# A change to a kernel

A Trainium2 kernel in raw Bass. Each change is traced through the code before it is run; then its result is given, and at the end why.

## The inputs

From the reference program:

~~~python
kernel_name = 'mk_vit_tower_d1_tok_img512_r4_a38f97'
~~~

The reference program's inputs, by name, type and shape:

~~~text
x: float32 [128, 64, 64, 3]
L0_tok_conv_w: float32 [16, 16, 15, 128]
L0_tok_conv_b: float32 [128]
L0_tok_gamma: float32 [128]
L0_tok_beta: float32 [128]
L0_tok_dense_w: float32 [128, 128]
L0_tok_dense_b: float32 [128]
L0_attn_wq: float32 [128, 128]
L0_attn_bq: float32 [128]
L0_attn_wk: float32 [128, 128]
L0_attn_bk: float32 [128]
L0_attn_wv: float32 [128, 128]
L0_attn_bv: float32 [128]
L0_attn_wg: float32 [128, 128]
L0_attn_bg: float32 [128]
L0_ffn_gate_w: float32 [64, 128]
L0_ffn_w1: float32 [64, 128, 64]
L0_ffn_w3: float32 [64, 128, 64]
L0_ffn_w2: float32 [64, 64, 128]
L0_ffn_sw1: float32 [128, 128]
L0_ffn_sw3: float32 [128, 128]
L0_ffn_sw2: float32 [128, 128]
~~~

## The kernel

This version passes the check below. Parts that the changes do not touch are left out, as marked.

~~~python
from contextlib import ExitStack
import numpy as np
import concourse.bass as bass
from concourse import mybir
F32 = mybir.dt.float32
BF16 = mybir.dt.bfloat16
I32 = mybir.dt.int32
U32 = mybir.dt.uint32
ALU = mybir.AluOpType
ACT = mybir.ActivationFunctionType
AX = mybir.AxisListType
P = 128
IMAGES, SIDE, CH = 128, 64, 3
PATCH = 16
GRID = SIDE // PATCH
T = GRID * GRID
TOKENS = IMAGES * T
NT = TOKENS // P
TG = 4
NG = NT // TG
GN = TG * P
TS = 2
NS = NT // TS
GB = IMAGES // NG
KP = PATCH * PATCH * CH
NCH = KP // P
NL = 3
HC = NCH // NL
EDGE = PATCH * CH
HEADS = 8
HD = P // HEADS
QM = 4
BP = 32
TB = 64
NTB = P // TB
AVC = QM * TB
NE = 64
TOPK = 2
CAP = 256
HID = 64
BLK = 128
EG = 4
NEG = NE // EG
NOV = 32
NWL = 4
WEX = NE // NWL
LN_TOK, LN = 1e-3, 1e-5
ROUTE_SCALE = 2.5
SLOTS = NE * CAP + NOV * BLK
DROP = SLOTS
ROWS = SLOTS + P
assert NE * CAP + TOKENS * TOPK <= DROP and CAP % P == 0
assert (TOKENS * TOPK) // (BLK + 1) < NOV
def constants():
    ident = np.eye(P, dtype=np.float32)
    center = ident - np.float32(1.0 / P)
    gam = (1.0 - 2.0 ** (-5.0 - np.arange(HEADS, dtype=np.float32))).astype(np.float32)
    j, i = np.arange(P)[:, None], np.arange(P)[None, :]
    keep = (j // T == i // T) & (j >= i)
    full = np.zeros((P, HEADS, P), np.float32)
    for h in range(HEADS):
        full[:, h] = np.where(keep, gam[h] ** np.maximum(j - i, 0).astype(np.float32), 0.0)
    decay = np.concatenate([full[c:c + TB, :, c:c + TB] for c in range(0, P, TB)])
    decay *= np.float32(HD ** -0.5)
    before = (j < i).astype(np.float32)
# ... lines 66 to 70 left out
NC_DECAY = HEADS * TB
NC_CONST = 3 * P + 2 * NE + QM + NC_DECAY
def tower(nc, xp, xe, wp, we, sq, w13, w2, vecs, rows, cst, out):
    ctx = ExitStack()
    with ctx:
        def sb(name, shape, dt=F32):
            return ctx.enter_context(nc.sbuf_tensor(name, shape, dt))
        def sem(name):
            return ctx.enter_context(nc.semaphore(name))
        buf = nc.dram_tensor("expert_rows", (ROWS, P), F32, kind="Internal").ap()
        C = sb("C", [P, NC_CONST])
# ... lines 82 to 88 left out
        V = sb("V", [P, 5])
        conv_b, gamma, beta, bq, bk = (V[:, n:n + 1] for n in range(5))
        R = sb("R", [P, 3 * P])
        vg_bias, dense_bias = R[:, 0:2 * P], R[:, 2 * P:3 * P]
        SQ = sb("SQ", [P, 8 * P + NE])
# ... lines 94 to 96 left out
        EW = sb("EW", [P, 2, NE, P])
        late_half = EW[:, 1].rearrange("p e n -> p (e n)")
        WP = late_half[:, 0:NCH * 5 * P].rearrange("p (l s c d) -> p l s c d", l=NL, s=5, c=HC)
        W = sb("W", [P, NCH, P])
        WE = sb("WE", [2 * EDGE, 2, P])
        gdw = sb("gdw", [P, P])
        WD = sb("WD", [P, P])
# ... lines 104 to 106 left out
        before = sb("before", [P, P], BF16)
# ... lines 108 to 113 left out
        FILLR = 16
        fill = late_half[:, NCH * 5 * P:NCH * 5 * P + FILLR * P].rearrange("p (r d) -> p r d", r=FILLR)
        XR = 8
        X = sb("X", [P, 2, NCH, GN])
        XE = sb("XE", [2 * EDGE, 2, 2, GN])
# ... lines 119 to 122 left out
        EPS, VE = sb("EPS", [P, 3]), sb("VE", [P, 3])
        stats = sb("stats", [P, 3, 6])
        MV = sb("MV", [P, 2, 3, 2])
        RS = sb("RS", [P, 2, 3])
        NM = sb("NM", [P, 2, 3])
# ... lines 128 to 130 left out
        vg = sb("vg", [P, 4, 2 * P])
        ST = sb("ST", [P, 2, HEADS, TB])
        go = sb("go", [P, P])
        xrow = sb("xrow", [P, XR, P])
        pw = sb("pw", [P, NT, TOPK])
        th = sb("th", [P, 2, NE])
        top = sb("top", [P, NT, 8])
        topi = sb("topi", [P, NT, 8], U32)
        OH = sb("OH", [P, 4, TOPK, NE], BF16)
        acc = sb("acc", [P, 3, TOPK, NE], BF16)
        ssum = sb("ssum", [P, NT, 1])
        srec = sb("srec", [P, NT, 1])
        mpos = sb("mpos", [P, TOPK, NE])
        pos = sb("pos", [P, TOPK])
        over = sb("over", [P, NT, TOPK])
        limit = sb("limit", [P, TOPK])
        slots = sb("slots", [P, TOPK, NT], U32)
        NW = 6
        NY = 4
        xb = sb("xb", [P, NW + 1, EG, P])
        w13o = sb("w13o", [P, EG, P])
        w2o = sb("w2o", [P, EG, P])
        xbT = sb("xbT", [P, 2, EG, BLK])
        gs = sb("gs", [P, 2, EG * BLK])
        hT = sb("hT", [P, 2, EG, BLK])
        ys = sb("ys", [P, NY, EG, P])
        shg = sb("shg", [P, TS * P])
        shT = sb("shT", [P, TS, P])
        ovv = sb("ovv", [P, NE])
        ovw = sb("ovw", [P, NE])
        ovl = sb("ovl", [P, NOV])
        ovf = sb("ovf", [P, NOV])
        ovrow = sb("ovrow", [P, NOV], I32)
        ovexp = sb("ovexp", [P, NOV], I32)
        ovm = sb("ovm", [P, NOV])
        ova = sb("ova", [P, NOV])
        ovc = sb("ovc", [P, 8])
        ovs = sb("ovs", [P, 1])
        ovn = sb("ovn", [P, 1], I32)
        pr = X[:, :, :, :].rearrange("p a c n -> p (a c n)")[:, 0:NT * TOPK * P].rearrange(
            "p (t k d) -> p t k d", t=NT, k=TOPK)
        bank = [ctx.enter_context(nc.psum_tensor(f"bank{n}", [P, 512], F32)) for n in range(5)]
        S = ctx.enter_context(nc.psum_tensor("scores", [P, 2, 512], F32))
        bank += [S[:, 0], S[:, 1], ctx.enter_context(nc.psum_tensor("bank7", [P, 512], F32))]
        CONV, A, TR, QK, VG, S0, S1, O = bank
        XT = A, S1
        GU = bank[2:4]
        Y = bank[4:6]
        SH1, SH3 = CONV[:, 0:TS * P], CONV[:, TS * P:2 * TS * P]
        c_in, decay_in, v_in, r_in, sq_in, we_in = (sem(n) for n in (
            "c_in", "decay_in", "v_in", "r_in", "sq_in", "we_in"))
        wp_in = [sem(f"wp_in{n}") for n in range(NL)]
        x_in = [[sem(f"x_in{n}_{part}") for part in range(NL + 1)] for n in range(2)]
        filled_tile, filled = sem("filled_tile"), sem("filled")
        spare_filled, drop_filled = sem("spare_filled"), sem("drop_filled")
        ones_set = sem("ones_set")
        w_ready, wd_in_ready, wd_ps, wd_ready, cvec_ready, bqm_ready, before_ready = (sem(n) for n in (
            "w_ready", "wd_in_ready", "wd_ps", "wd_ready", "cvec_ready", "bqm_ready", "before_ready"))
        conv_ps, yT_ready = sem("conv_ps"), sem("yT_ready")
        y_ps, ystat, h_ready, hstat, rs_ready, nm_ready, bvg_ready = (sem(n) for n in (
            "y_ps", "ystat", "h_ready", "hstat", "rs_ready", "nm_ready", "bvg_ready"))
        xn_ready, turned, xT_ready = sem("xn_ready"), sem("turned"), sem("xT_ready")
        qk_ps, vg_ps, qk_ready, vg_ready, g_ready = (sem(n) for n in (
            "qk_ps", "vg_ps", "qk_ready", "vg_ready", "g_ready"))
        s_ps, st_ready, av_ps, av_read, h2stat, h2_ready = (sem(n) for n in (
            "s_ps", "st_ready", "av_ps", "av_read", "h2stat", "h2_ready"))
        xf_ready, lg_ps, th_ready, oh_ready = (sem(n) for n in (
            "xf_ready", "lg_ps", "th_ready", "oh_ready"))
        base_ready, acc_ready, pos_ps, pos_read, slot_ready = (sem(n) for n in (
# ... lines 200 to 203 left out
        xb_in = [sem(f"xb_in{n}") for n in range(NW + 1)]
        w13_in, w2_in = [sem(f"w13_in{n}") for n in range(NWL)], [sem(f"w2_in{n}") for n in range(NWL)]
        ow_in = sem("ow_in")
        xbT_ps, xbT_ready, gu_ps, gs_ready, hT_ready, ey_ps, ys_ready = (sem(n) for n in (
            "xbT_ps", "xbT_ready", "gu_ps", "gs_ready", "hT_ready", "ey_ps", "ys_ready"))
        put, put_over, put_late = [sem(f"put{n}") for n in range(NY)], sem("put_over"), sem("put_late")
        sh_ps, shg_ready, shT_ready, so_ps, so_ready = (sem(n) for n in (
            "sh_ps", "shg_ready", "shT_ready", "so_ps", "so_ready"))
        pr_in = [sem(f"pr_in{n}") for n in range(NS)]
        fin_ready, stored = sem("fin_ready"), sem("stored")
        block = ctx.enter_context(nc.Block())
        NB = NEG + 1
        OVER = NEG - NY
        def group(i):
            return i if i < OVER else i - 1
        def loaded(i):
            return (NW, EG) if i == OVER else (group(i) % NW, group(i) // NW + 1)
        def run_before(g):
            return g + 1 if g < OVER else g + 2
        def stores(i):
            return len(range(i % NY, min(i, OVER), NY))
        MORE = NOV // EG - 1
        LAST = NT + 5
        FIRST2, LAST2 = 1, NT + 3
        def turns(i):
            return min(max(i - FIRST2 + 1, 0), LAST2 - FIRST2 + 1)
        FILLS = NE * CAP // P // FILLR
        SPARES = NOV * BLK // P // FILLR
        PACE = 6
        assert FILLS * FILLR * P == NE * CAP and SPARES * FILLR * P == NOV * BLK
        def first_blocks(g):
            return buf[g * EG * CAP:(g + 1) * EG * CAP].rearrange("(e s) w -> s e w", e=EG)[0:BLK]
        @block.sync
        def _(sp):
            def load_group(g):
                if g >= 2:
                    sp.wait_ge(conv_ps, g - 1)
                for n in range(NL):
                    if g == 0:
                        sp.dma_start(WP[:, n], wp[n]).then_inc(wp_in[n], 16)
                    sp.dma_start(X[:, g % 2, n * HC:(n + 1) * HC], xp[g, :, n * HC:(n + 1) * HC]
                                 ).then_inc(x_in[g % 2][n], 16)
                sp.dma_start(XE[:, g % 2], xe[g]).then_inc(x_in[g % 2][NL], 16)
# ... lines 247 to 250 left out
            sp.dma_start(C[:, 0:NC_CONST - NC_DECAY], cst[:, 0:NC_CONST - NC_DECAY]).then_inc(c_in, 16)
            sp.dma_start(R[:, :], rows.partition_broadcast(P)).then_inc(r_in, 16)
            load_group(1)
            sp.dma_start(decay, cst[:, NC_CONST - NC_DECAY:]).then_inc(decay_in, 16)
            for part in range(NL + 1):
                sp.wait_ge(x_in[1][part], 16)
            sp.wait_ge(filled_tile, 1)
            sp.dma_start(buf[SLOTS:ROWS], fill[:, 0]).then_inc(drop_filled, 16)
            main = buf[0:NE * CAP].rearrange("(p r) w -> p r w", p=P)
            spare = buf[NE * CAP:SLOTS].rearrange("(p r) w -> p r w", p=P)
            for n in range(FILLS):
                if n == 1:
                    load_group(2)
                sp.dma_start(main[:, n * FILLR:(n + 1) * FILLR], fill[:, :, :]).then_inc(filled, 16)
            load_group(3)
            for n in range(SPARES):
                sp.wait_ge(y_ps, PACE + n)
                sp.dma_start(spare[:, n * FILLR:(n + 1) * FILLR], fill[:, :, :]).then_inc(spare_filled, 16)
            def load_weights():
                for n in range(NWL):
                    c = slice(n * WEX, (n + 1) * WEX)
                    sp.wait_ge(y_ps, PACE + SPARES + n)
                    sp.dma_start(EW[:, 0, c], w13[c].rearrange("e d n -> d e n")).then_inc(w13_in[n], 16)
                sp.wait_ge(w_ready, NL)
                sp.wait_ge(filled, 16 * FILLS)
                sp.wait_ge(spare_filled, 16 * SPARES)
                for n in range(NWL):
                    c = slice(n * WEX, (n + 1) * WEX)
                    sp.wait_ge(y_ps, PACE + SPARES + NWL + n)
                    sp.dma_start(EW[HID:P, 1, c], w2[c].rearrange("e d n -> d e n")).then_inc(w2_in[n], 16)
            def load_rows(g):
                if g >= NW:
                    sp.wait_ge(xbT_ps, run_before(g - NW))
                sp.dma_start(xb[:, g % NW], first_blocks(g)).then_inc(xb_in[g % NW], 16)
            def load_overflow(n, e):
                row = sp.value_load(ovrow[0:1, bass.ds(n * EG + e, 1)], min_val=0,
                                    max_val=NE * CAP + (NOV - 1) * BLK)
                sp.dma_start(xb[:, NW, e], buf[bass.ds(row, BLK), :]).then_inc(xb_in[NW], 16)
                exp = sp.value_load(ovexp[0:1, bass.ds(n * EG + e, 1)], min_val=0, max_val=NE - 1)
                sp.dma_start(w13o[:, e],
                             w13[bass.ds(exp, 1)].rearrange("e d n -> (e d) n")).then_inc(ow_in, 16)
                sp.dma_start(w2o[HID:P, e],
                             w2[bass.ds(exp, 1)].rearrange("e d n -> (e d) n")).then_inc(ow_in, 16)
            def store_overflow(n, q):
                z = q % NY if q < NB else 0
                sp.wait_ge(ys_ready, q + 1)
                for e in range(EG):
                    row = sp.value_load(ovrow[0:1, bass.ds(n * EG + e, 1)], min_val=0,
                                        max_val=NE * CAP + (NOV - 1) * BLK)
                    sp.dma_start(buf[bass.ds(row, BLK), :], ys[:, z, e]).then_inc(put_over, 16)
            load_weights()
            for n in range(XR):
                sp.wait_ge(sent[n], 16 * TOPK * (NT // XR))
            for q in range(NW):
                load_rows(q)
            sp.wait_ge(list_ready, 1)
            for g in range(NW, NEG):
                if (g - NW) % 2 == 0 and (g - NW) // 2 < EG:
                    load_overflow(0, (g - NW) // 2)
                load_rows(g)
            store_overflow(0, OVER)
            for q in range(OVER + 1, NB):
                sp.wait_ge(ys_ready, q + 1)
                sp.dma_start(first_blocks(group(q)), ys[:, q % NY]).then_inc(put_late, 16)
            more = sp.value_load(ovn[0:1, 0:1], min_val=0, max_val=NOV // EG - 1)
            for n in range(MORE):
                with sp.If(more > n):
                    sp.wait_ge(ey_ps, NB + n)
                    for e in range(EG):
                        load_overflow(n + 1, e)
                    store_overflow(n + 1, NB + n)
            ov = out.rearrange("(t p) d -> p t d", p=P)
            for p in range(NS):
                sp.wait_ge(fin_ready, p + 1)
                sp.dma_start(ov[:, p * TS:(p + 1) * TS], h[:, p * TS:(p + 1) * TS]).then_inc(stored, 16)
            sp.wait_ge(stored, 16 * NS)
        @block.tensor
        def _(pe):
            def conv(g, j):
# ... lines 330 to 335 left out
                if j == 0 and g >= 1:
                    pe.wait_ge(yT_ready, g)
                if j < NCH:
                    w, x = W[:, j], X[:, g % 2, j]
                else:
                    w, x = WE[:, j - NCH], XE[:, g % 2, j - NCH]
                mm = nc.tensor.matmul(CONV[:, :], w, x, start=(j == 0), stop=(j == NCH + 1))
                if j == NCH + 1:
                    mm.then_inc(conv_ps, 1)
            def embed(t):
                pe.wait_ge(yT_ready, t // TG + 1)
                if t >= 1:
                    pe.wait_ge(h_ready, t)
                y = yT[:, t // TG % 2, t % TG * P:(t % TG + 1) * P]
                nc.tensor.transpose(A[:, 0:P], y, ident)
                nc.tensor.matmul(A[:, P:2 * P], y, WD[:, :], start=True, stop=True).then_inc(y_ps, 1)
            def turn(i):
                a, f = 0 <= i - 1 < NT, 0 <= i - 4 < NT
# ... lines 354 to 357 left out
                if f:
                    pe.wait_ge(xf_ready, i - 3)
                    mm = nc.tensor.transpose(TR[:, 0:P], xrow[:, (i - 4) % XR], ident)
                if a:
                    pe.wait_ge(xn_ready, i)
                    mm = nc.tensor.transpose(TR[:, P:2 * P], xn[:, (i - 1) % 2], ident)
                mm.then_inc(turned, 1)
            def project(t):
                pe.wait_ge(xT_ready, turns(t + 1))
                if t >= 1:
                    pe.wait_ge(qk_ready, t)
                nc.tensor.matmul(QK[:, 0:P], wq, xnT[:, t % 2], start=True, stop=True)
                nc.tensor.matmul(QK[:, P:2 * P], wk, xnT[:, t % 2], start=True, stop=True).then_inc(qk_ps, 1)
                if t >= 1:
                    pe.wait_ge(vg_ready, t)
                    pe.wait_ge(g_ready, t)
                else:
                    pe.wait_ge(bvg_ready, 1)
                    pe.wait_ge(ones_set, 1)
                nc.tensor.matmul(VG[:, 0:2 * P], xnT[:, t % 2], wvg, start=True, stop=False)
                nc.tensor.matmul(VG[:, 0:2 * P], ones[0:3 * BP, :], bvg[0:3 * BP, :], start=False, stop=True
                                 ).then_inc(vg_ps, 1)
            def scores(t):
                pe.wait_ge(qk_ready, t + 1)
                if t >= 1:
                    pe.wait_ge(st_ready, t)
                    pe.wait_ge(av_read, t)
                for c in range(NTB):
                    for n in range(2):
                        rows, toks = slice(n * P // 2, (n + 1) * P // 2), slice(c * TB, (c + 1) * TB)
                        mm = nc.tensor.matmul(S[toks, n, 0:QM * TB], kT[rows, t % 2, toks], qm[rows, t % 2, :, toks],
                                              start=True, stop=True)
                mm.then_inc(s_ps, 1)
            def attend(t):
                pe.wait_ge(vg_ready, t + 1)
                pe.wait_ge(st_ready, t + 1)
                for hh in range(HEADS):
                    for c in range(NTB):
                        toks = slice(c * TB, (c + 1) * TB)
                        mm = nc.tensor.matmul(S[toks, c, AVC + hh * HD:AVC + (hh + 1) * HD], ST[toks, t % 2, hh],
                                              vg[toks, t % 4, hh * HD:(hh + 1) * HD], start=True, stop=True)
                mm.then_inc(av_ps, 1)
            def places(t):
                pe.wait_ge(oh_ready, t + 1)
                if t == 0:
                    pe.wait_ge(before_ready, 1)
                    pe.wait_ge(ones_set, 1)
                if t >= 1:
                    pe.wait_ge(acc_ready, t)
                    pe.wait_ge(pos_read, t)
                else:
                    pe.wait_ge(base_ready, 1)
                for k in range(TOPK):
                    nc.tensor.matmul(O[:, 0:NE], before[:, :], OH[:, t % 4, k], start=(k == 0), stop=False)
                for k in range(TOPK):
                    mm = nc.tensor.matmul(O[:, 0:NE], ones[:, :], acc[:, t % 3, k], start=False, stop=(k == TOPK - 1))
                mm.then_inc(pos_ps, 1)
            def logits(t):
                pe.wait_ge(xT_ready, turns(t + 4))
                nc.tensor.matmul(TR[:, 0:NE], x2T[:, t], gw, start=True, stop=True).then_inc(lg_ps, 1)
            def shared_up(p):
                pe.wait_ge(xT_ready, turns(TS * (p + 1) + 3))
                if p == 0:
                    pe.wait_ge(yT_ready, NG)
                else:
                    pe.wait_ge(so_ready, p)
                x = x2T[:, p * TS:(p + 1) * TS].rearrange("p t n -> p (t n)")
                nc.tensor.matmul(SH1, s1, x, start=True, stop=True)
                nc.tensor.matmul(SH3, s3, x, start=True, stop=True).then_inc(sh_ps, 1)
            def shared_down(p):
                pe.wait_ge(shT_ready, p + 1)
                for n in range(TS):
                    mm = nc.tensor.matmul(SH1[:, n * P:(n + 1) * P], shT[:, n], s2, start=True, stop=True)
                mm.then_inc(so_ps, 1)
            for j in range(NCH + 2):
                conv(0, j)
            pe.wait_ge(c_in, 16)
            pe.wait_ge(sq_in, 16)
            pe.wait_ge(wd_in_ready, 1)
            nc.tensor.matmul(QK[:, 0:P], center, gdw[:, :], start=True, stop=True)
            nc.tensor.matmul(VG[:, 0:P], betab[:, :], dw, start=True, stop=True).then_inc(wd_ps, 1)
            pe.wait_ge(wd_ready, 1)
            pe.wait_ge(cvec_ready, 1)
            def conv_step(i, n):
                g, j = (i + 1) // TG + 1, 2 * ((i + 1) % TG) + n
                if i == 0:
                    conv(g, n)
                if g < NG:
                    conv(g, j)
            embed(0)
# ... lines 448 to 465 left out
            pe.wait_ge(pos_read, NT)
            for k in range(TOPK):
                mm = nc.tensor.matmul(O[:, 0:NE], ones[:, :], acc[:, NT % 3, k], start=(k == 0), stop=(k == TOPK - 1))
            mm.then_inc(count_ps, 1)
            def turn_rows(q, u, v=0, first=False, back=2):
                if not first:
                    pe.wait_ge(xbT_ready, q - back + 1)
                for e in range(EG):
                    mm = nc.tensor.transpose(XT[u][:, e * BLK:(e + 1) * BLK], xb[:, v, e], ident)
                mm.then_inc(xbT_ps, 1)
            def gate_up(q, u, w, first=False, back=2):
                if not first:
                    pe.wait_ge(hT_ready, q - back + 1)
                pe.wait_ge(xbT_ready, q + 1)
                for e in range(EG):
                    mm = nc.tensor.matmul(GU[u][:, e * BLK:(e + 1) * BLK], w[:, e], xbT[:, u, e],
                                          start=True, stop=True)
                mm.then_inc(gu_ps, 1)
            def down(q, u, w, first=False, back=2):
                if not first:
                    pe.wait_ge(ys_ready, q - back + 1)
                pe.wait_ge(hT_ready, q + 1)
                for e in range(EG):
                    mm = nc.tensor.matmul(Y[u][:, e * P:(e + 1) * P], hT[HID:P, u, e], w[HID:P, e],
                                          start=True, stop=True)
                mm.then_inc(ey_ps, 1)
            for i in range(NB + 2):
                if i < NB:
                    v, uses = loaded(i)
                    pe.wait_ge(xb_in[v], 16 * uses)
                    turn_rows(i, i % 2, v, first=i < 2)
                if 0 <= i - 1 < NB:
                    q = i - 1
                    if q == OVER:
                        pe.wait_ge(ow_in, 32 * EG)
                        gate_up(q, q % 2, w13o)
                    else:
                        g = group(q)
                        pe.wait_ge(w13_in[g * EG // WEX], 16)
                        gate_up(q, q % 2, EW[:, 0, g * EG:(g + 1) * EG], first=q < 2)
                if 0 <= i - 2 < NB:
                    q = i - 2
                    if q == OVER:
                        down(q, q % 2, w2o)
                    else:
                        g = group(q)
                        pe.wait_ge(w2_in[g * EG // WEX], 16)
                        down(q, q % 2, EW[:, 1, g * EG:(g + 1) * EG], first=q < 2)
            for p in range(NS):
                shared_up(p)
                shared_down(p)
            more = pe.value_load(ovn[0:1, 0:1], min_val=0, max_val=NOV // EG - 1)
            for n in range(MORE):
                with pe.If(more > n):
                    pe.wait_ge(xb_in[NW], 16 * EG * (n + 2))
                    pe.wait_ge(ow_in, 32 * EG * (n + 2))
                    turn_rows(n + NB, 0, NW, back=1)
                    gate_up(n + NB, 0, w13o, back=1)
                    down(n + NB, 0, w2o, back=1)
        @block.scalar
        def _(act):
            def evac_y(g):
                act.wait_ge(conv_ps, g + 1)
                if g == 0:
                    act.wait_ge(v_in, 16)
                if g >= 2:
                    act.wait_ge(y_ps, TG * (g - 1))
                nc.scalar.activation(yT[:, g % 2].rearrange("d (b p) -> d b p", p=T),
                                     CONV[:, :].rearrange("d (p b) -> d b p", p=T),
                                     ACT.Identity, bias=conv_b).then_inc(yT_ready, 1)
            def evac_turned(i):
                act.wait_ge(turned, turns(i))
# ... lines 538 to 540 left out
                if a and f:
                    first, second = i - 4, NT + (i - 1) % 2
                    out, src = xT[:, first:second + 1:second - first], TR[:, 0:2 * P].rearrange("p (k n) -> p k n", k=2)
                elif a:
                    out, src = xnT[:, (i - 1) % 2], TR[:, P:2 * P]
                else:
                    out, src = x2T[:, i - 4], TR[:, 0:P]
                nc.scalar.activation(out, src, ACT.Copy).then_inc(xT_ready, 1)
            def norm_h(t):
                act.wait_ge(nm_ready, t + 2)
                if t >= 2:
                    act.wait_ge(turned, turns(t - 1))
                b = (t + 1) % 2
                nc.scalar.activation(xn[:, t % 2], h[:, t], ACT.Identity, bias=NM[:, b, 1:2], scale=RS[:, b, 1:2]
                                     ).then_inc(xn_ready, 1)
            def norm_h2(t):
                act.wait_ge(nm_ready, t + 5)
                if t >= XR:
                    act.wait_ge(sent[t % XR], 16 * TOPK * (t // XR))
                    act.wait_ge(turned, turns(t - XR + 4))
                b = t % 2
                nc.scalar.activation(xrow[:, t % XR], h[:, t], ACT.Identity, bias=NM[:, b, 2:3], scale=RS[:, b, 2:3]
                                     ).then_inc(xf_ready, 1)
            def evac_qk(t):
                act.wait_ge(qk_ps, t + 1)
                if t == 0:
                    act.wait_ge(bqm_ready, 1)
                if t >= 2:
                    act.wait_ge(s_ps, t - 1)
                for m in range(QM):
                    nc.scalar.activation(qm[:, t % 2, m], QK[:, 0:P], ACT.Identity,
                                         bias=bqm[:, m:m + 1], scale=head[:, m:m + 1])
                nc.scalar.activation(kT[:, t % 2], QK[:, P:2 * P], ACT.Identity, bias=bk).then_inc(qk_ready, 1)
            def evac_vg(t):
                act.wait_ge(vg_ps, t + 1)
                if t >= 4:
                    act.wait_ge(av_ps, t - 3)
                    act.wait_ge(av_read, t - 3)
                nc.scalar.activation(vg[:, t % 4, 0:P], VG[:, 0:P], ACT.Copy).then_inc(vg_ready, 1)
                nc.scalar.activation(vg[:, t % 4, P:2 * P], VG[:, P:2 * P], ACT.Silu).then_inc(g_ready, 1)
            def tanhs(t):
                act.wait_ge(lg_ps, t + 1)
                if t >= 2:
                    act.wait_ge(oh_ready, t - 1)
                nc.scalar.activation(th[:, t % 2], TR[:, 0:NE], ACT.Tanh, scale=0.5).then_inc(th_ready, 1)
            def shared_gate(p):
                act.wait_ge(sh_ps, p + 1)
                if p >= 1:
                    act.wait_ge(shT_ready, p)
                nc.scalar.activation(shg[:, :], SH1, ACT.Silu).then_inc(shg_ready, 1)
# ... lines 591 to 594 left out
            act.wait_ge(wd_ps, 1)
            nc.scalar.activation(WD[:, :], QK[:, 0:P], ACT.Copy).then_inc(wd_ready, 1)
            for i in range(LAST):
                if 0 <= i - 4 < NT:
# ... lines 599 to 603 left out
                if 0 <= i - 4 < NT:
                    tanhs(i - 4)
                if i % TG == 2 and i // TG + 1 < NG:
                    evac_y(i // TG + 1)
                if 0 <= i - 1 < NT:
                    evac_qk(i - 1)
                    evac_vg(i - 1)
            def evac_rows(q, u, v=0, first=False, back=2):
                act.wait_ge(xbT_ps, q + 1)
                if not first:
                    act.wait_ge(gu_ps, q - back + 1)
                nc.scalar.activation(xbT[:, u].rearrange("p e s -> p (e s)"), XT[u][:, :], ACT.Copy
                                     ).then_inc(xbT_ready, 1)
            def gate(q, u, v=0, first=False, back=2):
                act.wait_ge(gu_ps, q + 1)
                if not first:
                    act.wait_ge(hT_ready, q - back + 1)
                nc.scalar.activation(gs[HID:P, u], GU[u][0:HID, :], ACT.Silu).then_inc(gs_ready, 1)
            for i in range(NB + 1):
                if i < NB:
# ... lines 624 to 634 left out
        def _(dve):
            steps = [0]
            def own(ins):
                steps[0] += 1
                ins.then_inc(dve_step, 1)
                dve.wait_ge(dve_step, steps[0])
            for n in range(NL):
# ... lines 642 to 644 left out
                for s in range(2, 5):
                    ins = nc.vector.tensor_tensor(W[:, c], W[:, c], WP[:, n, s], ALU.add)
                    if s == 4:
                        ins.then_inc(w_ready, 1)
                    else:
                        own(ins)
# ... lines 651 to 655 left out
            nc.vector.tensor_copy(before[:, :], before_f).then_inc(before_ready, 1)
            nc.vector.tensor_scalar(bqm[:, :], head, bq, None, ALU.mult).then_inc(bqm_ready, 1)
            dve.wait_ge(r_in, 16)
            dve.wait_ge(wd_ps, 1)
            nc.vector.tensor_tensor(cvec[:, :], VG[:, 0:P], dense_bias, ALU.add).then_inc(cvec_ready, 1)
            def step(ins):
                steps[0] += 1
                ins.then_inc(dve_step, 1)
                return steps[0]
            def y_stats(t):
                dve.wait_ge(y_ps, t + 1)
                if t == 0:
                    dve.wait_ge(ones_set, 1)
                s = step(nc.vector.bn_stats(stats[:, 0], A[:, 0:P]))
                dve.wait_ge(dve_step, s)
                nc.vector.bn_aggr(MV[:, t % 2, 0], stats[:, 0]).then_inc(ystat, 1)
            def choose(t):
                dve.wait_ge(th_ready, t + 1)
                s = step(nc.vector.max(top[:, t], th[:, t % 2]))
                dve.wait_ge(dve_step, s)
                s = step(nc.vector.max_index(topi[:, t], top[:, t], th[:, t % 2]))
                if t >= 4:
                    dve.wait_ge(pos_ps, t - 3)
                dve.wait_ge(dve_step, s)
                nc.vector.tensor_tensor(OH[:, t % 4], expert.unsqueeze(1).broadcast_to([P, TOPK, NE]),
                                        topi[:, t, 0:TOPK].unsqueeze(2).broadcast_to([P, TOPK, NE]),
                                        ALU.is_equal).then_inc(oh_ready, 1)
            def accumulate(t):
                dve.wait_ge(oh_ready, t + 1)
                if t == 0:
                    dve.wait_ge(base_ready, 1)
                else:
                    dve.wait_ge(acc_ready, t)
                if t >= 2:
                    dve.wait_ge(pos_ps, t - 1)
                nc.vector.tensor_tensor(acc[:, (t + 1) % 3], acc[:, t % 3], OH[:, t % 4], ALU.add).then_inc(acc_ready, 1)
            def gated(t):
                dve.wait_ge(av_ps, t + 1)
                dve.wait_ge(g_ready, t + 1)
                for c in range(NTB):
                    toks = slice(c * TB, (c + 1) * TB)
                    ins = nc.vector.tensor_tensor(go[toks], S[toks, c, AVC:AVC + P], vg[toks, t % 4, P:2 * P], ALU.mult)
                ins.then_inc(av_read, 1)
            def attended(t):
                dve.wait_ge(av_read, t + 1)
                dve.wait_ge(xn_ready, t + 1)
                nc.vector.tensor_tensor(h[:, t], h[:, t], go[:, :], ALU.add).then_inc(h2_ready, 1)
                dve.wait_ge(h2_ready, t + 1)
                s = step(nc.vector.bn_stats(stats[:, 2], h[:, t]))
                dve.wait_ge(nm_ready, t + 3)
                dve.wait_ge(dve_step, s)
                nc.vector.bn_aggr(MV[:, t % 2, 2], stats[:, 2]).then_inc(h2stat, 1)
            def place(t):
# ... lines 709 to 711 left out
                nc.vector.tensor_tensor(mpos[:, :, :], O[:, 0:NE].unsqueeze(1).broadcast_to([P, TOPK, NE]),
                                        OH[:, t % 4], ALU.mult).then_inc(pos_read, 1)
                dve.wait_ge(pos_read, t + 1)
                s = step(nc.vector.tensor_reduce(pos[:, :], mpos[:, :, :], AX.X, ALU.add))
# ... lines 716 to 718 left out
                nc.vector.scalar_tensor_tensor(out=slots[:, :, t], in0=over[:, t], scalar=float(DROP), in1=pos[:, :],
                                               op0=ALU.mult, op1=ALU.max).then_inc(slot_ready, 1)
            def embedded(t):
                dve.wait_ge(rs_ready, t + 1)
                if t == 0:
                    dve.wait_ge(cvec_ready, 1)
                nc.vector.scalar_tensor_tensor(out=h[:, t], in0=A[:, P:2 * P], scalar=RS[:, t % 2, 0:1],
                                               in1=cvec[:, :], op0=ALU.mult, op1=ALU.add).then_inc(h_ready, 1)
                dve.wait_ge(h_ready, t + 1)
                s = step(nc.vector.bn_stats(stats[:, 1], h[:, t]))
                dve.wait_ge(dve_step, s)
                nc.vector.bn_aggr(MV[:, (t + 1) % 2, 1], stats[:, 1]).then_inc(hstat, 1)
            def decay_scores(t):
                dve.wait_ge(s_ps, t + 1)
                if t == 0:
                    dve.wait_ge(decay_in, 16)
                if t >= 2:
                    dve.wait_ge(av_ps, t - 1)
                nc.vector.tensor_tensor(
                    ST[:, t % 2].rearrange("p (n m) i -> p n (m i)", m=QM), S[:, :, 0:QM * TB],
                    decay.rearrange("p (n f) -> p n f", n=2), ALU.mult).then_inc(st_ready, 1)
            def shared_hidden(p):
                dve.wait_ge(shg_ready, p + 1)
                if p >= 1:
                    dve.wait_ge(so_ps, p)
                nc.vector.tensor_tensor(shT[:, :].rearrange("p t n -> p (t n)"), SH3, shg[:, :],
                                        ALU.mult).then_inc(shT_ready, 1)
            def shared_add(p):
                dve.wait_ge(so_ps, p + 1)
                hp = h[:, p * TS:(p + 1) * TS].rearrange("p t n -> p (t n)")
                nc.vector.tensor_tensor(hp, SH1, hp, ALU.add).then_inc(so_ready, 1)
            def split_bias():
                own(nc.vector.tensor_copy(bpart[:, 0], vg_bias))
                own(nc.vector.tensor_tensor(brest[:, 0], vg_bias, bpart[:, 0], ALU.subtract))
                own(nc.vector.tensor_copy(bpart[:, 1], brest[:, 0]))
                own(nc.vector.tensor_tensor(brest[:, 1], brest[:, 0], bpart[:, 1], ALU.subtract))
                own(nc.vector.tensor_copy(bpart[:, 2], brest[:, 1]))
                for n in range(3):
                    ins = nc.vector.tensor_copy(bvg[n * BP:n * BP + 1], bpart[n * BP:n * BP + 1, n])
                ins.then_inc(bvg_ready, 1)
            y_stats(0)
            for i in range(LAST):
# ... lines 761 to 778 left out
            own(nc.vector.scalar_tensor_tensor(out=ovw[:, :], in0=expert, scalar=-float(CAP), in1=O[:, 0:NE],
                                               op0=ALU.mult, op1=ALU.add))
            own(nc.vector.scalar_tensor_tensor(out=ovv[:, :], in0=ovw[:, :], scalar=BLK + 0.5, in1=left,
                                               op0=ALU.is_gt, op1=ALU.mult))
            for n in range(NOV // 8):
                src, dst = (ovv, ovw) if n % 2 == 0 else (ovw, ovv)
                own(nc.vector.max(ovl[:, 8 * n:8 * n + 8], src[:, :]))
                if n < NOV // 8 - 1:
                    own(nc.vector.match_replace(dst[:, :], ovl[:, 8 * n:8 * n + 8], src[:, :], 0.0))
            own(nc.vector.tensor_scalar(ovf[:, :], ovl[:, :], -1.0, float(NE), ALU.mult, ALU.add))
            nc.vector.tensor_scalar(ovm[:, :], ovl[:, :], 0.5, None, ALU.is_gt)
            own(nc.vector.tensor_scalar(ova[:, :], expert[:, 0:NOV], -1.0, -float(BLK), ALU.add, ALU.mult))
            own(nc.vector.tensor_tensor(ovm[:, :], ovm[:, :], ova[:, :], ALU.mult))
            own(nc.vector.scalar_tensor_tensor(out=ovm[:, :], in0=expert[:, 0:NOV], scalar=float(BLK),
                                               in1=ovm[:, :], op0=ALU.mult, op1=ALU.add))
            nc.vector.scalar_tensor_tensor(out=ovrow[:, :], in0=ovf[:, :], scalar=float(CAP),
                                           in1=ovm[:, :], op0=ALU.mult, op1=ALU.add)
            nc.vector.tensor_scalar(ovexp[:, :], ovf[:, :], float(NE - 1), None, ALU.min)
            own(nc.vector.tensor_scalar(ovc[:, :], ovl[:, ::EG], 0.5, None, ALU.is_gt))
            own(nc.vector.tensor_reduce(ovs[:, :], ovc[:, 1:], AX.X, ALU.add))
            nc.vector.tensor_copy(ovn[:, :], ovs[:, :]).then_inc(list_ready, 1)
            chosen = top[:, :, 0:TOPK]
            own(nc.vector.tensor_scalar(chosen, chosen, 0.5, 0.5, ALU.mult, ALU.add))
            own(nc.vector.scalar_tensor_tensor(out=ssum[:, :, :], in0=top[:, :, 0:1], scalar=1e-20,
                                               in1=top[:, :, 1:2], op0=ALU.add, op1=ALU.add))
            own(nc.vector.reciprocal(srec[:, :, :], ssum[:, :, :]))
            own(nc.vector.scalar_tensor_tensor(out=pw[:, :, :], in0=chosen, scalar=ROUTE_SCALE,
                                               in1=srec[:, :, :].broadcast_to([P, NT, TOPK]),
                                               op0=ALU.mult, op1=ALU.mult))
            own(nc.vector.scalar_tensor_tensor(out=pw[:, :, :], in0=over[:, :, :], scalar=0.5, in1=pw[:, :, :],
                                               op0=ALU.is_lt, op1=ALU.mult))
            def hidden(q, u, v=0, first=False, back=2):
                dve.wait_ge(gs_ready, q + 1)
                if not first:
                    dve.wait_ge(ey_ps, q - back + 1)
                nc.vector.tensor_tensor(hT[HID:P, u].rearrange("p e s -> p (e s)"), GU[u][HID:P, :],
                                        gs[HID:P, u], ALU.mult).then_inc(hT_ready, 1)
            def evac_out(q, u):
                dve.wait_ge(ey_ps, q + 1)
                z = q % NY if q < NB else 0
                if q >= NY:
                    dve.wait_ge(put[z], 16 * (stores(q) if q < NB else stores(NY * NB)))
                if q >= NB:
                    dve.wait_ge(put_late, 16 * (NB - 1 - OVER))
                if q >= NB or q == OVER + NY:
                    dve.wait_ge(put_over, 16 * EG * max(q - NB + 1, 1))
                nc.vector.tensor_copy(ys[:, z].rearrange("p e n -> p (e n)"), Y[u][:, :]).then_inc(ys_ready, 1)
            for i in range(NB + 2):
                if 0 <= i - 1 < NB:
                    hidden(i - 1, (i - 1) % 2, first=i - 1 < 2)
                if 0 <= i - 2 < NB:
                    evac_out(i - 2, (i - 2) % 2)
            for p in range(NS):
                shared_hidden(p)
                shared_add(p)
            more = dve.value_load(ovn[0:1, 0:1], min_val=0, max_val=NOV // EG - 1)
            for n in range(MORE):
                with dve.If(more > n):
                    hidden(n + NB, 0, back=1)
                    evac_out(n + NB, 0)
            for p in range(NS):
                dve.wait_ge(pr_in[p], 16 * TOPK * TS)
                dve.wait_ge(so_ready, p + 1)
                for k in range(TOPK):
                    for t in range(p * TS, (p + 1) * TS):
                        ins = nc.vector.scalar_tensor_tensor(out=h[:, t], in0=pr[:, t, k], scalar=pw[:, t, k:k + 1],
                                                             in1=h[:, t], op0=ALU.mult, op1=ALU.add)
                        if k < TOPK - 1:
                            last = step(ins)
                    if k < TOPK - 1:
                        dve.wait_ge(dve_step, last)
                ins.then_inc(fin_ready, 1)
        @block.gpsimd
        def _(pool):
            steps = [0]
            def own(ins):
                steps[0] += 1
                ins.then_inc(pool_step, 1)
                pool.wait_ge(pool_step, steps[0])
            pool.memset(fill[:, :, :], 0.0).then_inc(filled_tile, 1)
# ... lines 859 to 866 left out
            pool.memset(acc[:, 0, 1], 0.0)
            pool.tensor_scalar(acc[:, 0, 0], expert, CAP / P, None, ALU.mult).then_inc(base_ready, 1)
            def rstd(i):
                if i < NT:
# ... lines 871 to 883 left out
                for k in (1, 2):
                    ins = pool.tensor_scalar(NM[:, b, k:k + 1], MV[:, b, k, 0:1], RS[:, b, k:k + 1], -1.0,
                                             ALU.mult, ALU.mult)
                ins.then_inc(nm_ready, 1)
            def send(t, k):
                pool.wait_ge(slot_ready, t + 1)
                pool.wait_ge(xf_ready, t + 1)
                if t == 0:
                    pool.wait_ge(filled, 16 * FILLS)
                    pool.wait_ge(drop_filled, 16)
                pool.indirect_dma_start(
                    buf, bass.IndirectOffsetOnAxis(ap=slots[:, k, t:t + 1], axis=0),
                    xrow[:, t % XR], None).then_inc(sent[t % XR], 16)
# ... lines 897 to 904 left out
            for q in range(OVER):
                pool.wait_ge(ys_ready, q + 1)
                pool.dma_start(first_blocks(group(q)), ys[:, q % NY]).then_inc(put[q % NY], 16)
            more = pool.value_load(ovn[0:1, 0:1], min_val=0, max_val=NOV // EG - 1)
            for n in range(MORE):
                with pool.If(more > n):
                    pool.wait_ge(put_over, 16 * EG * (n + 2))
            pool.wait_ge(put_over, 16 * EG)
            pool.wait_ge(put_late, 16 * (NB - 1 - OVER))
            for z in range(NY):
                pool.wait_ge(put[z], 16 * stores(NY * NB + z))
            pool.wait_ge(conv_ps, NG)
            for t in range(NT):
                for k in range(TOPK):
# ... lines 919 to 921 left out
def kernel(x, L0_tok_conv_w, L0_tok_conv_b, L0_tok_gamma, L0_tok_beta, L0_tok_dense_w, L0_tok_dense_b,
# ... lines 923 to 950 left out
    rows = np.concatenate([np.asarray(L0_attn_bv), np.asarray(L0_attn_bg), np.asarray(L0_tok_dense_b)])
# ... lines 952 to 954 left out
    for name, a in (("xp", xp), ("xe", xe), ("wp", wp), ("we", we), ("sq", sq), ("w13", w13),
# ... lines 956 to 958 left out
        args.append(nc.dram_tensor(name, a.shape, mybir.dt.from_np(a.dtype), kind="ExternalInput").ap())
    res = nc.dram_tensor("out", (TOKENS, P), F32, kind="ExternalOutput").ap()
# ... lines 961 to 964 left out
~~~

## The check

Each version is built for the chip and then run in the instruction-level simulator with its race detector on. The run must end, and the outputs must be finite and agree with the reference within bounds. A version can fail by a data race, a semaphore race, a deadlock, NaN or inf, wrong values, a read of memory that it has not written, or a refusal by the build. The simulator fills memory that was never written with NaN and refuses most reads of bytes that still belong to an earlier tile.

## Change 1, to the kernel above

~~~diff
--- before.py
+++ after.py
@@ -40,6 +40,7 @@
 HID = 64
 BLK = 128
 EG = 4
+PE_EX = 2
 NEG = NE // EG
 NOV = 32
 NWL = 4
@@ -149,10 +150,10 @@
         NY = 4
         xb = sb("xb", [P, NW + 1, EG, P])
         w13o = sb("w13o", [P, EG, P])
-        w2o = sb("w2o", [P, EG, P])
+        w2o = sb("w2o", [P, EG // PE_EX, P])
         xbT = sb("xbT", [P, 2, EG, BLK])
         gs = sb("gs", [P, 2, EG * BLK])
-        hT = sb("hT", [P, 2, EG, BLK])
+        hT = sb("hT", [P, 2, EG // PE_EX, BLK])
         ys = sb("ys", [P, NY, EG, P])
         shg = sb("shg", [P, TS * P])
         shT = sb("shT", [P, TS, P])
@@ -173,9 +174,8 @@
         S = ctx.enter_context(nc.psum_tensor("scores", [P, 2, 512], F32))
         bank += [S[:, 0], S[:, 1], ctx.enter_context(nc.psum_tensor("bank7", [P, 512], F32))]
         CONV, A, TR, QK, VG, S0, S1, O = bank
-        XT = A, S1
+        XT = A, VG
         GU = bank[2:4]
-        Y = bank[4:6]
         SH1, SH3 = CONV[:, 0:TS * P], CONV[:, TS * P:2 * TS * P]
         c_in, decay_in, v_in, r_in, sq_in, we_in = (sem(n) for n in (
             "c_in", "decay_in", "v_in", "r_in", "sq_in", "we_in"))
@@ -275,9 +275,10 @@
                 sp.wait_ge(filled, 16 * FILLS)
                 sp.wait_ge(spare_filled, 16 * SPARES)
                 for n in range(NWL):
-                    c = slice(n * WEX, (n + 1) * WEX)
+                    c = slice(n * WEX // PE_EX, (n + 1) * WEX // PE_EX)
                     sp.wait_ge(y_ps, PACE + SPARES + NWL + n)
-                    sp.dma_start(EW[HID:P, 1, c], w2[c].rearrange("e d n -> d e n")).then_inc(w2_in[n], 16)
+                    sp.dma_start(EW[:, 1, c], w2.rearrange("(q a) h n -> (a h) q n", a=PE_EX)[:, c]
+                                 ).then_inc(w2_in[n], 16)
             def load_rows(g):
                 if g >= NW:
                     sp.wait_ge(xbT_ps, run_before(g - NW))
@@ -289,7 +290,8 @@
                 exp = sp.value_load(ovexp[0:1, bass.ds(n * EG + e, 1)], min_val=0, max_val=NE - 1)
                 sp.dma_start(w13o[:, e],
                              w13[bass.ds(exp, 1)].rearrange("e d n -> (e d) n")).then_inc(ow_in, 16)
-                sp.dma_start(w2o[HID:P, e],
+                a = e % PE_EX
+                sp.dma_start(w2o[a * HID:(a + 1) * HID, e // PE_EX],
                              w2[bass.ds(exp, 1)].rearrange("e d n -> (e d) n")).then_inc(ow_in, 16)
             def store_overflow(n, q):
                 z = q % NY if q < NB else 0
@@ -485,9 +487,10 @@
                 if not first:
                     pe.wait_ge(ys_ready, q - back + 1)
                 pe.wait_ge(hT_ready, q + 1)
-                for e in range(EG):
-                    mm = nc.tensor.matmul(Y[u][:, e * P:(e + 1) * P], hT[HID:P, u, e], w[HID:P, e],
-                                          start=True, stop=True)
+                for p in range(EG // PE_EX):
+                    for a in range(PE_EX):
+                        rows, at = slice(a * HID, (a + 1) * HID), (u * EG // PE_EX + p) * P
+                        mm = nc.tensor.matmul(S[:, a, at:at + P], hT[rows, u, p], w[rows, p], start=True, stop=True)
                 mm.then_inc(ey_ps, 1)
             for i in range(NB + 2):
                 if i < NB:
@@ -510,7 +513,7 @@
                     else:
                         g = group(q)
                         pe.wait_ge(w2_in[g * EG // WEX], 16)
-                        down(q, q % 2, EW[:, 1, g * EG:(g + 1) * EG], first=q < 2)
+                        down(q, q % 2, EW[:, 1, g * EG // PE_EX:(g + 1) * EG // PE_EX], first=q < 2)
             for p in range(NS):
                 shared_up(p)
                 shared_down(p)
@@ -811,8 +814,11 @@
                 dve.wait_ge(gs_ready, q + 1)
                 if not first:
                     dve.wait_ge(ey_ps, q - back + 1)
-                nc.vector.tensor_tensor(hT[HID:P, u].rearrange("p e s -> p (e s)"), GU[u][HID:P, :],
-                                        gs[HID:P, u], ALU.mult).then_inc(hT_ready, 1)
+                up = GU[u][HID:P, :].rearrange("p (q a s) -> p a q s", a=PE_EX, s=BLK)
+                gate = gs[HID:P, u].rearrange("p (q a s) -> p a q s", a=PE_EX, s=BLK)
+                for a in range(PE_EX):
+                    ins = nc.vector.tensor_tensor(hT[a * HID:(a + 1) * HID, u], up[:, a], gate[:, a], ALU.mult)
+                ins.then_inc(hT_ready, 1)
             def evac_out(q, u):
                 dve.wait_ge(ey_ps, q + 1)
                 z = q % NY if q < NB else 0
@@ -822,7 +828,10 @@
                     dve.wait_ge(put_late, 16 * (NB - 1 - OVER))
                 if q >= NB or q == OVER + NY:
                     dve.wait_ge(put_over, 16 * EG * max(q - NB + 1, 1))
-                nc.vector.tensor_copy(ys[:, z].rearrange("p e n -> p (e n)"), Y[u][:, :]).then_inc(ys_ready, 1)
+                half = EG // PE_EX * P
+                nc.vector.tensor_copy(ys[:, z].rearrange("p (q a) n -> p a q n", a=PE_EX),
+                                      S[:, :, u * half:(u + 1) * half].rearrange("p a (q n) -> p a q n", n=P)
+                                      ).then_inc(ys_ready, 1)
             for i in range(NB + 2):
                 if 0 <= i - 1 < NB:
                     hidden(i - 1, (i - 1) % 2, first=i - 1 < 2)
~~~

### Trace

1. Hunks in order.
- `PE_EX = 2`: new constant.
- `w2o` becomes [128, 2, 128]; `hT` becomes [128, 2, 2, 128]. Both shrink.
- `XT = A, VG` (was `A, S1`); `Y` removed.
- w2 load: destination `EW[:, 1, c]`, all 128 partitions, 8 pairs per DMA, `w2_in[n]`.
- Overflow load: `w2o[a*64:(a+1)*64, e // 2]`, `ow_in`.
- `down`: four matmuls into `S[:, a, at:at + P]`, operand rows `a*64..`, `ey_ps`.
- `down` call: weight slice by pair.
- `hidden`: two multiplies, `hT_ready` on the last.
- `evac_out`: copy from `S[:, :, u*half:(u+1)*half]`, `ys_ready`.

2. Bank map. `CONV, A, TR, QK, VG, S0, S1, O = bank` gives list positions 0 to 7. `S` is [128, 2, 512] fp32, so `S[:, 0]` and `S[:, 1]` are one 2 KiB bank each. Before: `XT` = A, S1; `GU` = TR, QK; `Y = bank[4:6]` = VG, S0. Each `u` had a bank of its own. After: `XT` = A, VG; `GU` unchanged; the down output lies in S0 and S1, with `a` choosing the bank and `u` choosing columns.

3. w2 load, layout. `(q a) h n -> (a h) q n` on [64, 64, 128] gives [128, 32, 128]. The strides are a = 8192 and h = 128 × 64 = 8192, so `(a h)` merges into one step of 128. `c` for n = 0 is 0:8 and for n = 3 is 24:32; destination `EW[:, 1, c]` is [128, 8, 128], matching. Partition a*64+h of pair q holds expert 2q+a, row h.

4. w2 load, aliasing. Pairs 0:32 cover `late_half` elements 0:4096. `WP` covers 0:6·5·128 = 3840 and `fill` 3840:5888, so the new write, now also on partitions 0-63, overlaps both. Are their readers done? `sp.wait_ge(w_ready, NL)`, `sp.wait_ge(filled, 16 * FILLS)` and `sp.wait_ge(spare_filled, 16 * SPARES)` stand before the loop. The DMA reading `fill[:, 0]` signals `drop_filled`, which this queue does not wait on. `fill[:, 0]` is elements 3840:3968, pair 30, written by n = 3. That DMA waits `y_ps` ≥ 6+2+4+3 = 15, so embed(14) is done, which needs `h_ready` ≥ 14. Whether that chain includes `xf_ready` of tile 8, hence `sent[0]` and `pool.wait_ge(drop_filled, 16)`, depends on the main loops, which are left out. Before the change expert 30 fell in n = 1 at `y_ps` ≥ 13, so the overlapping write is now issued later than before, never earlier.

5. w2 consumer. Group g reads pairs 2g:2g+2 after `pe.wait_ge(w2_in[g * EG // WEX], 16)`. g = 0: pairs 0:2, n = 0. g = 7: pairs 14:16, n = 1 holds 8:16. g = 15: pairs 30:32, n = 3. Every read is covered by the DMA it waits on.

6. Overflow load. e = 0..3 fills (rows 0:64, pair 0), (64:128, 0), (0:64, 1), (64:128, 1): all of `w2o`. Two `ow_in` increments of 16 per e remain, 128 in total, equal to `32 * EG`.

7. `hidden`. `GU[u]` column block e = 2q+a, so `up[:, a]` is [64, 2, 128] over q, and `hT[a*64:(a+1)*64, u]` is [64, 2, 128]. Inputs: one PSUM, one SBUF, both from partition 64. For a = 0 the output starts at partition 0. The Trainium skill, "VectorE: DVE Perf Modes", describes the compiler's start-partition check as comparing SBUF inputs, and its hang needs two SBUF inputs; only one exists here. The two multiplies write disjoint partitions and neither reads the other's output. `hT_ready` rides on the second only; the first is on the same in-order queue, and completion order for it is not claimed here.

8. `down` values. Expert 2p+a: stationary `hT[rows, u, p]` [64, 128], moving `w[rows, p]` [64, 128], same start partition, output [128, 128]. The two row tiles write different banks, S0 for a = 0 and S1 for a = 1, so no two row tiles share a bank. `at` parses as (u·4 // 2 + p)·128: u = 0 gives 0, 128; u = 1 gives 256, 384. Each matmul has `start=True, stop=True`, so cleared bits harm no open group. `evac_out` reads columns u·256:(u+1)·256 of both banks as [a, q, n] into `ys` slot (q a), expert 2q+a. Every byte read was written by the same `down`, and the mapping is right.

9. `XT[1] = VG`. Writer `turn_rows(1)` follows `pe.wait_ge(xb_in[1], 16)`, whose load follows `sp.wait_ge(sent[n], ...)` for all tiles. `send(15)` needs `xf_ready` 16, issued by `norm_h2(15)` after `nm_ready` 20, downstream of `gated(15)` and its `g_ready` wait. The last `evac_vg` read of VG is therefore finished. Later trips: `turn_rows(q)` waits `xbT_ready` q−1, the read of the same bank two trips back. From `turn_rows(1)` on, VG has no other user now that `Y` is gone.

10. Bank sharing between `down(q+1)` and `evac_out(q)`. The waits in `down` are `pe.wait_ge(ys_ready, q - back + 1)` with back = 2 and `pe.wait_ge(hT_ready, q + 1)`. Does anything hold `down(q+1)` until `evac_out(q)` finishes? Vector order: i = 1: hidden(0); i = 2: hidden(1), evac_out(0); i = 3: hidden(2), evac_out(1). Tensor order: i = 2 ends with down(0); i = 3 holds turn_rows(3), gate_up(2), down(1).
- `evac_out(0)` waits `ey_ps` ≥ 1 and reads S0 and S1, columns 0:256, 128 partitions.
- `down(1)` has `first=True`, so no `ys_ready` wait; it waits `hT_ready` ≥ 2, raised by hidden(1), which comes before evac_out(0). It writes S0 and S1, columns 256:512, 128 partitions.
- Ahead of it, `gate_up(2)` waits `hT_ready` ≥ 1 and `xbT_ready` ≥ 3; `turn_rows(3)` waits `xbT_ready` ≥ 2 and `xb_in[3]`. None derives from `ys_ready` ≥ 1.
So a TensorE write and a VectorE read of the same banks and quadrants are unordered.

11. Middle and last trips. `down(8)` (u = 0) waits `ys_ready` ≥ 7, meaning evac_out(6), and `hT_ready` ≥ 9; evac_out(7) raises the count to 8 and is not awaited, while reading columns 256:512 of the banks down(8) writes. `down(16)` waits `ys_ready` ≥ 15 and is unordered with evac_out(15) likewise. The bytes are disjoint, but the Trainium skill, "PSUM — Partial Sum Buffer", states that two engines on one bank and quadrant collide even at different columns, and that guarding must be by bank, not address. The old layout kept these two in VG and S0, which is what made back = 2 sufficient.

12. Extra overflow rounds use back = 1: `down(17)` waits `ys_ready` ≥ 17, all earlier evacuations, so these are ordered. Semaphore counts per call are unchanged, so no wait becomes unreachable.

13. Weighing. Shapes, indices and values hold, and no operand traced breaks a stated rule. The missing order of step 10 is structural: it is present on every schedule, from down(1) against evac_out(0) through all later trips. A build objection to the shifted output partition in step 7 would come earlier but has no support in the stated rules. The version is expected to stop on a PSUM bank conflict in the `scores` tensor.

Verdict before the run: it fails with a data race (chance of passing: 14 in 100).

### Result

The version failed with a data race.

~~~text
PsumBankConflict: PSUM bank conflict (core 0): PE WRITE(scores) and the earlier DVE READ(scores) both use PSUM bank 5, partitions 0-31, and nothing orders them: the earlier instruction is DVE instruction #374 and engine PE is only synchronized with DVE instructions through #373.
Prior Instruction I-4596 : DVE TensorCopy wait:S[ey_ps]>=1 out=[dt.float32@ys_set:[[2048, 128], [128, 2], [256, 2], [1, 128]]] in=[dt.float32@scores_set:[[1024, 128], [512, 2], [1, 256]]]  update:S[ys_ready]++1
Current Instruction I-2679 :  PE Matmult wait:S[hT_ready]>=2 out=[dt.float32@scores_set+256:[[1024, 128], [1, 128]]] in=[dt.float32@EW_set+8448:[[16384, 64], [1, 128]], dt.float32@hT_set+256:[[512, 64], [1, 128]]] start_tensor_calc=True stop_tensor_calc=True tile_size=(64, 128) tile_position=(0, 0) 
~~~

## Trying a fix

Step 10 found this: DVE #374 is `evac_out(0)`, and the PE write is `down(1)`, whose `hT_ready` wait reaches only #373. With both `u` halves in each bank, every `down(q)`, q = 1 included, must await evacuation q - 1.

~~~diff
--- before.py
+++ after.py
@@ -484,5 +484,5 @@
                                           start=True, stop=True)
                 mm.then_inc(gu_ps, 1)
-            def down(q, u, w, first=False, back=2):
+            def down(q, u, w, first=False, back=1):
                 if not first:
                     pe.wait_ge(ys_ready, q - back + 1)
@@ -514,5 +514,5 @@
                         g = group(q)
                         pe.wait_ge(w2_in[g * EG // WEX], 16)
-                        down(q, q % 2, EW[:, 1, g * EG // PE_EX:(g + 1) * EG // PE_EX], first=q < 2)
+                        down(q, q % 2, EW[:, 1, g * EG // PE_EX:(g + 1) * EG // PE_EX], first=q < 1)
             for p in range(NS):
                 shared_up(p)
~~~

`down(q)` now waits `ys_ready` ≥ q, so `evac_out(q - 1)` has left both banks; the `w2o` call gets this by default. No cycle appears: that evacuation needs `down(q - 1)`, stores of older slots, and `hidden(q)` ahead of it, whose `gate_up(q)` is already issued. Counts and space stay unchanged. The residual risk is a later fault behind the first conflict, such as the pair mapping or overflow rounds, though both trace cleanly. Chance of passing: 88 in 100.

The patched version passed the check.

The run confirms that the added order removes the conflict and uncovers no further fault; the patched version was not run on a chip. The patch cures the fault and keeps the pairing of experts. It gives up the overlap of `down(q)` with `evac_out(q - 1)`, as the shared banks require. Two banks for each `u`, one for each row tile, would be another mend.

## Why change 1 failed

The rule comes from the Trainium skill, "PSUM — Partial Sum Buffer": two engines on one bank and quadrant collide even at disjoint columns. In the original kernel the same waits sufficed because `Y = bank[4:6]` gave each `u` its own bank.

A chip would be harmed wherever the two overlap in time (not run): the skill page reports status 1004 and mostly wrong data for a colliding reader.

The trace in hindsight. The forecast was right, and by the real cause. Step 10 decided it. Step 3 is false in "a = 8192 and h = 128 × 64 = 8192": the stride of h is 128; the merge holds because 64 × 128 = 8192. Steps 4 and 9 rested on left-out main loops. The build accepted the shifted output partition of step 7, and the patched version passed with those lines and those of steps 4 and 9, in the simulator only. The failing version stopped before the later pairs of step 11; the patched version orders them too.

To carry over. When a change packs the two halves of a double-buffered matmul output into columns of shared PSUM banks, check the writer's waits against the reader of the other half: a wait two trips back is enough only if the halves share no quadrant of a bank, or if some other wait orders the two.
